# A change to a kernel

A Trainium2 kernel in raw Bass. Each change is traced through the code before it is run; then its result is given, and at the end why.

## The inputs

From the reference program:

~~~python
kernel_name = 'mk_adj_preln_d4_adj_r2_7baa1c'
~~~

The reference program's inputs, by name, type and shape:

~~~text
x: float32 [128, 64, 384]
adj: float32 [128, 64, 64]
L0_gnn_W_left: float32 [2, 384, 384]
L0_gnn_W_right: float32 [2, 384, 384]
L0_gnn_W_lin: float32 [2, 384, 384]
L0_gnn_b_lin: float32 [2, 384]
L0_gnn_ln_a: float32 [2, 384]
L0_gnn_ln_b: float32 [2, 384]
L1_gnn_Wq: float32 [384, 384]
L1_gnn_bq: float32 [384]
L1_gnn_Wk: float32 [384, 384]
L1_gnn_bk: float32 [384]
L1_gnn_Wv: float32 [384, 384]
L1_gnn_bv: float32 [384]
L1_gnn_beta: float32 []
L2_gnn_Wl: float32 [2, 384, 384]
L2_gnn_bl: float32 [2, 384]
L2_gnn_Ws: float32 [2, 384, 384]
L2_gnn_bs: float32 [2, 384]
L2_gnn_Wr: float32 [2, 384, 384]
L2_gnn_br: float32 [2, 384]
L2_gnn_ln_w: float32 [2, 384]
L2_gnn_ln_b: float32 [2, 384]
L3_gnn_Wq: float32 [384, 384]
L3_gnn_Wk: float32 [384, 384]
L3_gnn_Wv: float32 [384, 384]
L3_gnn_bv: float32 [384]
L3_gnn_Wo: float32 [384, 384]
L3_gnn_bo: float32 [384]
~~~

## The kernel

This version passes the check below. Parts that the changes do not touch are left out, as marked.

~~~python
import itertools
from contextlib import ExitStack
import numpy as np
import concourse.bass as bass
from concourse import mybir
F32 = mybir.dt.float32
F32R = mybir.dt.float32r
ALU = mybir.AluOpType
ACT = mybir.ActivationFunctionType
AX = mybir.AxisListType
P = 128
S = 64
H = 384
C = H // P
B = 128
T = 4
GT = T * P
NG = B * S // GT
HEADS = 12
HD = H // HEADS
HC = P // HD
PAIRS = HEADS // 2
LOOP = NG // 2 - 1
LEAD = 32
TEMPER = float(np.sqrt(H))
SCALE1 = 1.0 / float(np.sqrt(np.float32(HD)))
SCALE3 = H ** -0.5
UNBIAS = float(np.sqrt(H / (H - 1.0)))
MASKED = -9000000000000000.0
LN_EPS = 1e-5
(V_L0B0, V_L0B1, V_L0A0, V_L0A1, V_L0N0, V_L0N1, V_BQ, V_BK, V_BV, V_BL0, V_BL1, V_BS0, V_BS1, V_BR0, V_BR1,
 V_G0, V_G1, V_N0, V_N1, V_BV3, V_BO3) = range(21)
K_ID, K_SIDE, K_TRI = range(3)
PHASES = [
# ... lines 35 to 46 left out
COLS = [r for ph in PHASES for r in ph["cols"]]
class Group:
    def __init__(self, n, turn, p, lead=False):
        self.n, self.turn, self.p, self.lead = n, turn, p, lead
    def __add__(self, d):
        return Group(self.n, self.turn, self.p + d)
    @property
    def par(self):
        return self.p % 2
    @property
    def index(self):
        return self.turn * 2 + self.p
    @property
    def slot(self):
        return ((self.turn + self.p // 2) % 2) * 2 + self.p % 2
    @property
    def kind(self):
        return PHASES[self.n]["kind"]
    @property
    def third(self):
        return self.kind == "att3"
    @property
    def att(self):
        return self.kind.startswith("att")
    @property
    def norm(self):
        return PHASES[self.n]["norm"]
    @property
    def second(self):
        return PHASES[self.n]["second"]
class Steps:
    def __init__(self, sem):
        self.sem, self.per, self.base = sem, [], [LEAD]
    def at(self, g, k):
        per = self.per[g.n]
        return g.turn * (2 * per) + (g.p * per + k + 1 + self.base[g.n])
    def add_phase(self, per):
        self.per.append(per)
        self.base.append(self.base[-1] + NG * per)
class Loads:
    def __init__(self, sems):
        self.sems, self.base = sems, [1]
    def sem(self, g):
        return self.sems[g.par]
    def at(self, g):
        return g.turn * 16 + 16 * (g.p // 2 + 1 + self.base[g.n])
    def add_phase(self, used):
        self.base.append(self.base[-1] + (NG // 2 if used else 0))
def graph_layers(nc, x_in, adj, adj_q, adj_t, w_all, v_all, v_cols, beta, masks, x_mid, z_mid, out):
    x_view = [t.rearrange("(g t p) f -> g p t f", p=P, t=T) for t in (x_in, x_mid, z_mid, out)]
# ... lines 97 to 100 left out
    with ExitStack() as ctx:
        def sb(name, shape, dt=F32):
            return ctx.enter_context(nc.sbuf_tensor(name, shape, dt))
        def sem(name):
            return ctx.enter_context(nc.semaphore(name))
# ... lines 106 to 111 left out
        halfs = sb("halfs", [P, 2, T])
        x_ring = sb("x_ring", [P, 4, T, H])
        z_sb = sb("z_sb", [P, T, H])
        def f32r(first, *shape):
            view = fast[:, first:first + int(np.prod(shape))]
            names = "abcde"[:len(shape)]
            return view.rearrange(f"p ({' '.join(names)}) -> p {' '.join(names)}", **dict(zip(names, shape)))
        WM, HM = C * H, C * (GT + S)
# ... lines 120 to 133 left out
        v_x = sb("v_x", [P, T, 2, PAIRS, 2 * HD + 2])
        ROOM = 12352
        room = sb("room", [P, ROOM])
        psum = ctx.enter_context(nc.psum_tensor("psum", [P, 8, 512], F32))
        pp = [psum[:, b, :] for b in (0, 1)]
        s_bank, tp, ob = psum[:, 2:6, 0:C * S], psum[:, 6, 0:H], psum[:, 7, :]
        at = [0]
        SMALL_ATT = 4 * C * GT + 2 * HEADS * S + PAIRS * P + 2 * H + 16
        UPPER = SMALL_ATT + 8 * HEADS + 16
        SMALL = UPPER + T * H + 3 * T * S + 2 * T * S
        def take(*shape):
            n = int(np.prod(shape))
            view = room[:, at[0]:at[0] + n]
            at[0] += n
            assert at[0] <= ROOM, at[0]
            names = "abcde"[:len(shape)]
            if len(shape) == 1:
                return view
            return view.rearrange(f"p ({' '.join(names)}) -> p {' '.join(names)}",
                                  **dict(zip(names, shape)))
# ... lines 154 to 157 left out
        o_n = take(2, H)
        at[0] = SMALL_ATT
        mx, am, sums, rinv = (take(2, HEADS) for _ in range(4))
        at[0] = 0
        h_full = take(2, C, GT)
        n_T = take(C, T, 2, 2, S)
        lin = take(T, H + 1)
        y4 = take(T, H)
        at[0] = UPPER
        sides = take(T, 2, S)
        v_sb = take(T, 2, S)
        ut, et = take(T, S), take(T, S)
        d_k = take(T, S)
        at[0] = SMALL
        bstat4, bmv4 = take(T, 6), take(T, 2)
        root4, rden4, den4, scl4, nscl4 = (take(T) for _ in range(5))
        at[0] = 2 * C * GT
        lin_l = take(T, H)
        lin_s = take(T, H)
        c4 = take(T, H)
        y4c = c4
        at[0] = UPPER
        lin_r = take(T, H)
        es, dm, dj = take(T, S), take(T, S), take(T, S)
        d_x2 = take(2, T, S)
        at[0] = SMALL
        bstat4c, bmv4c = take(T, 6), take(T, 2)
        nmax4 = take(T)
        nms4, esum4, dsum4, diag4 = (take(2, T) for _ in range(4))
        rden4c, rsq4, vv4, scl4c, nscl4c = (take(T) for _ in range(5))
        lin3 = (lin_l, lin_s, lin_r)
        names = ("bn ag ve rstd nb z relu hi lo pp evac_t evac_n s stt mxr absr sub ex sm ri n0 tp pt av o "
                 "olo y xr xb bm bm2 aup alt t1 t2 t3 um nm dd dg dT dT2 cx cc bs ba rp rr vv sq dn rc nbb z1 m1 m2 m3 th mu ninth fs di").split()
        st = {n: Steps(sem(f"{n}_done")) for n in names}
        ld = {n: Loads([sem(f"{n}_even"), sem(f"{n}_odd")]) for n in "x_in z_in adj_in adj_in2 stored".split()}
        settled = sem("settled")
        boot, mask_in, par_in = sem("boot"), sem("mask_in"), sem("par_in")
        col_in, w_split = sem("col_in"), sem("w_split")
        w_in = [sem("w_in_even"), sem("w_in_odd")]
        v_set = sem("v_set")
        blocks_set = sem("blocks_set")
        init_done = sem("init_done")
        A = {n: s.at for n, s in st.items()}
        def done(ins, name):
            return ins.then_inc(st[name].sem, 1)
        def after(eng, name, g, k):
            eng.wait_ge(st[name].sem, A[name](g, k))
        def settle(eng):
            eng.sem_inc(settled, 1)
        def steps_of(ph):
            kind = ph["kind"]
            used = "th hi lo pp evac_n s ex tp " + {
                "gnn": "relu evac_t aup mu t3 dT cx bs ba rp sq dn rc nbb z1 ",
                "gcn": "relu ninth fs um nm dd dg sm di dT cx cc bs ba rp rr vv sq nbb z1 ",
                "att1": "evac_t stt mxr sub ri pt av o xr bm bm2 ",
                "att3": "evac_t stt mxr absr sub sm rc ri n0 pt av o olo y xb xr ",
            }[kind]
            used += "" if ph["norm"] else "bn ag ve rstd nb z "
            used += "m1 m2 xr " if ph["second"] else ""
            used = [name for name in used.split() if kind != "gnn" or name != "tp"]
            whole = "ve rstd nb bm bm2 " + {"gnn": "s mu t3 ex dT rp sq dn rc nbb",
                                            "gcn": "ninth s nm um dd dg sm di tp rp rr vv sq nbb"}.get(kind, "")
            per = {name: 0 if name not in used else C if name in ("relu", "hi", "lo", "th") else
                   1 if name in whole.split() else T for name in st}
# ... lines 222 to 231 left out
        for ph in PHASES:
            for name, per in steps_of(ph).items():
                st[name].add_phase(per)
            for name, loads in ld.items():
                loads.add_phase(bool(ph["norm"]) if name == "z_in" else ph["kind"] == "gnn" if name == "adj_in2" else True)
        def result_of(G):
            return "z1" if PHASES[G.n]["first"] else "xr"
        def sweep(eng, n, body, cross=None):
            for turn in range(LOOP):
                for p in (0, 1):
                    g = Group(n, turn, p)
                    body(g, g + 1, g + 2)
            g, h = Group(n, LOOP, 0), Group(n, LOOP, 1)
            if n + 1 == len(PHASES):
                body(g, h, None)
                body(h, None, None)
            else:
                lead = Group(n + 1, 0, 0, lead=True)
                body(g, h, lead)
                (cross or body)(h, lead, lead + 1)
        def rows(G):
            return rows_all[:, 0:5] if G.n % 2 == 0 else rows_all[:, 5:8]
        def w_slot(G, m):
            return (0, 1, 2)[m] if G.n % 2 == 0 else (3, 4, 5, 0)[m]
        def emptied(eng, X, c):
            after(eng, "lo" if X.att else "relu", X, c)
        def bank_of(G, slot):
            return pp[(G.p + 1 + slot) % 2]
        def turn_bank(F, c):
            slot = {"gnn": H_SLOT, "gcn": GH_SLOT, "att1": A1H_SLOT, "att3": A3H_SLOT}[F.kind][c]
            return bank_of(F, slot)
        T_SLOT, N_SLOT, H_SLOT = (0, 1, 2, 3, 4, 5), (6, 10, 11, 12), (7, 8, 9)
        def slot_of(j):
            return T_SLOT[j] if j < 2 * C else N_SLOT[j - 2 * C]
        A1_SLOT, A1H_SLOT = (0, 1, 2, 3, 4, 5, 7, 9, 11, 12), (6, 8, 10)
        A3_SLOT, A3H_SLOT, Y_SLOT = (0, 1, 2, 3, 5, 6, 8, 11, 13, 15), (7, 10, 12), (4, 9, 14, 16)
        def heads(u):
            return u.rearrange("p (i e d) -> p i e d", e=2, d=HD)
        G_SLOT, GH_SLOT = (0, 1, 2, 3, 4, 5, 6, 7, 11, 12, 13, 14), (8, 9, 10)
        def par_total(n):
            return 16 * sum(len(p["rows"]) for p in PHASES[:n + 1])
        def w_total(n):
            return sum(len(p["mats"]) for p in PHASES[:n + 1])
        block = ctx.enter_context(nc.Block())
        @block.sync
        def _(sp):
            def load_x(g, index):
                src = x_view[0 if g.n < 2 else 1]
                sp.wait_ge(ld["stored"].sem(g), ld["stored"].at(g + -4))
                sp.dma_start(x_ring[:, bass.ds(g.slot, 1)].rearrange("p a t f -> p (a t) f"),
                             src[bass.ds(index, 1)].rearrange("a p t f -> p (a t) f")).then_inc(
                                 ld["x_in"].sem(g), 16)
            def load_z(g, index):
                after(sp, "th", g + -1, C - 1)
                sp.dma_start(z_sb[:], x_view[2][bass.ds(index, 1)].rearrange("a p t f -> p (a t) f")).then_inc(
                    ld["z_in"].sem(g), 16)
            def load_adj(g, index):
                view = adjq_view if g.kind == "gnn" else adjc_view
                sp.dma_start(adjc[:, g.par], view[bass.ds(index, 1)].rearrange(
                    "a p t k -> p (a t) k")).then_inc(ld["adj_in"].sem(g), 16)
                if g.kind == "gnn":
                    sp.dma_start(biasc[:, g.par], adjt_view[bass.ds(index, 1)].rearrange(
                        "a p t q -> p (a t) q")).then_inc(ld["adj_in2"].sem(g), 16)
            def load_w(n, m):
                k = w_total(n - 1) + m
                if k >= 2:
                    sp.wait_ge(w_split, 2 * (k - 1))
                sp.dma_start(w_raw[:, k % 2], w_view[PHASES[n]["mats"][m]]).then_inc(w_in[k % 2], 16)
            def load_rows(n):
                for i, r in enumerate(PHASES[n]["rows"]):
                    sp.dma_start(rows(Group(n, 0, 0))[:, i], v_all[r:r + 1, :].to_broadcast([P, H])).then_inc(par_in, 16)
            def store(g):
                after(sp, result_of(g), g, T - 1)
                dst = x_view[2] if PHASES[g.n]["first"] else x_view[3] if g.n == len(PHASES) - 1 else x_view[1]
                sp.dma_start(dst[bass.ds(g.index, 1)].rearrange("a p t f -> p (a t) f"),
                             x_ring[:, bass.ds(g.slot, 1)].rearrange("p a t f -> p (a t) f")).then_inc(
                                 ld["stored"].sem(g), 16)
            def body(g, X, Z):
                if X and X.norm:
                    load_z(X, X.index)
                store(g)
                if X:
                    load_adj(X, X.index)
                if Z:
                    load_x(Z, Z.index)
            sp.wait_ge(boot, 1)
            sp.dma_start(x_ring[:, 0], x_view[0][0]).then_inc(ld["x_in"].sem(Group(0, 0, 0)), 16)
            sp.dma_start(mask[:], masks.rearrange("m p f -> p m f")).then_inc(mask_in, 16)
            sp.dma_start(beta_sb[:], beta.to_broadcast([P, 1])).then_inc(mask_in, 16)
            load_w(0, 0)
            load_w(0, 1)
            sp.wait_ge(init_done, 1)
            load_x(Group(0, 0, 1), 1)
            load_w(0, 2)
            for i, r in enumerate(COLS):
                sp.dma_start(cols_all[:, i], v_cols[r]).then_inc(col_in, 16)
            load_rows(0)
            for p in (0, 1):
                load_adj(Group(0, 0, p), p)
            for p in (2, 3):
                load_x(Group(0, 0, p), p)
            for n in range(len(PHASES)):
                for turn in range(LOOP - 1):
                    for p in (0, 1):
                        g = Group(n, turn, p)
                        body(g, g + 2, g + 4)
                more = n + 1 < len(PHASES)
                for k in range(4):
                    g = Group(n, LOOP - 1 + k // 2, k % 2)
                    nxt = Group(n + 1, 0, k) if more else None
                    if more and k == 0:
                        load_rows(n + 1)
                        load_w(n + 1, 0)
                        load_w(n + 1, 1)
                    body(g, g + 2 if k < 2 else Group(n + 1, 0, k - 2) if more else None, nxt)
                    if more and k == 1:
                        load_w(n + 1, 2)
                    if more and k == 2 and len(PHASES[n + 1]["mats"]) > 3:
                        load_w(n + 1, 3)
            for par in (0, 1):
                sp.wait_ge(ld["stored"].sems[par], 16 * ld["stored"].base[-1])
        @block.gpsimd
        def _(pool):
            for s in st.values():
                pool.sem_inc(s.sem, LEAD)
            for s in ld.values():
                for q in s.sems:
                    pool.sem_inc(q, 16)
            nc.gpsimd.memset(halfs[:, 0], 0.5).then_inc(boot, 1)
            nc.gpsimd.memset(halfs[:, 1], -0.5).then_inc(init_done, 1)
            pool.wait_ge(init_done, 1)
            pool.wait_ge(mask_in, 32)
            def norm_root(g):
                if g.norm:
                    return
                after(pool, "ve", g, 0)
                after(pool, "z", g, -1)
                done(nc.gpsimd.tensor_tensor(rstd[:], ve[:], halfs[:, 1], ALU.pow), "rstd")
            def n_sides(g):
                pool.wait_ge(ld["adj_in"].sem(g), ld["adj_in"].at(g))
                pool.wait_ge(ld["adj_in2"].sem(g), ld["adj_in2"].at(g))
                after(pool, "mu", g + -1, 0)
                after(pool, "dT", g + -1, 0)
                side = mask[:, K_SIDE].rearrange("p (s k) -> p s k", k=S)
                done(nc.gpsimd.tensor_tensor(sides[:, :, 0], biasc[:, g.par],
                                             side[:, 0].unsqueeze(1).to_broadcast([P, T, S]), ALU.mult), "aup")
                done(nc.gpsimd.tensor_tensor(sides[:, :, 1], adjc[:, g.par],
                                             side[:, 1].unsqueeze(1).to_broadcast([P, T, S]), ALU.mult), "aup")
            def n_keep_d(g):
                after(pool, "ex", g, 0)
                after(pool, "cx", g + -1, 1)
                after(pool, "aup", g, 1)
                done(nc.gpsimd.tensor_tensor(d_k, et, biasc[:, g.par], ALU.mult), "dT")
            def n_sigma(g):
                after(pool, "ba", g, T - 1)
                after(pool, "dn", g + -1, 0)
                done(nc.gpsimd.tensor_tensor(root4, bmv4[:, :, 1], halfs[:, 0], ALU.pow), "sq")
            def affine(g, t):
                y_t, r = (y4, 1) if g.kind == "gnn" else (y4c, 3)
                after(pool, "z1", g, t)
                done(nc.gpsimd.tensor_tensor(y_t[:, t], y_t[:, t], rows(g)[:, r], ALU.mult), "m1")
                after(pool, "m1", g, t)
                done(nc.gpsimd.tensor_tensor(y_t[:, t], y_t[:, t], rows(g)[:, r + 1], ALU.add), "m2")
            def n_body(g, F, X):
                if F:
                    n_sides(F)
                n_sigma(g)
                if X:
                    norm_root(X)
                if g.second:
                    for t in range(T):
                        affine(g, t)
                if F:
                    n_keep_d(F)
            def a_shift(g, t):
                b = t % 2
                after(pool, "mxr", g, t)
                if g.third:
                    after(pool, "absr", g, t)
                done(nc.gpsimd.tensor_tensor(s_sb[:, b], s_sb[:, b], mx[:, b].unsqueeze(2).to_broadcast([P, HEADS, S]),
                                             ALU.subtract), "sub")
            def a_weigh(g, t):
                b = t % 2
                if g.third:
                    after(pool, "ri", g, t)
                    done(nc.gpsimd.tensor_tensor(s_sb[:, b], s_sb[:, b],
                                                 rinv[:, b].unsqueeze(2).to_broadcast([P, HEADS, S]),
                                                 ALU.mult), "n0")
            def a_add(g, t):
                x_t = x_ring[:, bass.ds(g.slot, 1), t].rearrange("p a f -> p (a f)")
                if t == 0:
                    pool.wait_ge(ld["x_in"].sem(g), ld["x_in"].at(g))
                    after(pool, "z", g, T - 1)
                if g.third:
                    settle(pool)
                    done(nc.gpsimd.tensor_tensor(x_t, x_t, rows(g)[:, 1], ALU.add), "xb")
                else:
                    after(pool, "o", g, t)
                    settle(pool)
                    done(nc.gpsimd.tensor_tensor(x_t, x_t, o_n[:, t % 2], ALU.add), "xr")
# ... lines 432 to 448 left out
            def c_attend(G):
                pool.wait_ge(ld["adj_in"].sem(G), ld["adj_in"].at(G))
                after(pool, "ex", G, T - 1)
                entry = G.lead and G.n == 3
                if not entry:
                    after(pool, "tp", G + -1, 0)
                    after(pool, "sm", G + -1, 0)
                done(nc.gpsimd.tensor_tensor(dm, es, adjc[:, G.par], ALU.mult), "dd")
                after(pool, "dd", G, 0)
                if not entry:
                    after(pool, "di", G + -1, 0)
                eye = mask[:, K_TRI, S:2 * S].unsqueeze(1).to_broadcast([P, T, S])
                done(nc.gpsimd.tensor_tensor(dj, dm, eye, ALU.mult), "dg")
            def c_sigma(g):
                after(pool, "vv", g, 0)
                after(pool, "nbb", g + -1, 0)
                after(pool, "z1", g + -1, T - 1)
                done(nc.gpsimd.tensor_tensor(scl4c, vv4, halfs[:, 1], ALU.pow), "sq")
            def c_body(g, F, X):
                if X:
                    norm_root(X)
                if F:
                    c_attend(F)
                c_sigma(g)
                if g.second:
                    for t in range(T):
                        affine(g, t)
            def to_att(g, F, X):
                (n_sigma if g.kind == "gnn" else c_sigma)(g)
                norm_root(X)
                for t in range(T):
                    affine(g, t)
                a_shift(F, 0)
                a_shift(F, 1)
                a_weigh(F, 0)
            def to_gcn(g, F, X):
                a_shift(g, 2)
                norm_root(X)
                a_add(g, 0)
                a_shift(g, 3)
                a_add(g, 1)
                a_add(g, 2)
                c_attend(F)
                a_add(g, 3)
            first = Group(0, 0, 0)
            norm_root(first)
            norm_root(first + 1)
            nc.gpsimd.memset(lin[:, :, H:H + 1], 1.0).then_inc(blocks_set, 1)
            pool.wait_ge(blocks_set, 1)
            pool.wait_ge(par_in, par_total(0))
            n_sides(first)
            n_keep_d(first)
            nc.gpsimd.memset(v_x[:], 0.0).then_inc(v_set, 1)
            pool.wait_ge(v_set, 1)
            for e in (0, 1):
                nc.gpsimd.memset(v_x[e * S:(e + 1) * S, :, :, :, 2 * HD + e:2 * HD + e + 1], 1.0).then_inc(v_set, 1)
            pool.wait_ge(v_set, 3)
            for n in range(len(PHASES)):
                pool.wait_ge(par_in, par_total(n))
                sweep(pool, n, *((n_body,), (n_body, to_att), (a_body, to_gcn), (c_body,), (c_body, to_att), (a_body,))[n])
        @block.tensor
        def _(pe):
            pe.wait_ge(boot, 1)
            pe.wait_ge(mask_in, 32)
            ident = mask[:, K_ID]
            def split_ready(G, m):
                if G.lead:
                    pe.wait_ge(w_split, 2 * (w_total(G.n - 1) + m + 1))
            def turn(X, c, dst):
                if c == 0:
                    if X.norm:
                        pe.wait_ge(ld["z_in"].sem(X), ld["z_in"].at(X))
                    else:
                        after(pe, "z", X, T - 1)
                by_half = dst.rearrange("p (i a b k) -> p i b a k", i=2, a=2, b=2)
                for t in range(T):
                    mm = nc.tensor.transpose(by_half[:, t // 2, t % 2] if X.kind == "gnn" else dst[:, t * P:(t + 1) * P],
                                             z_sb[:, t, c * P:(c + 1) * P], ident)
                done(mm, "th")
            def project(G, dst, m, c_out=None, row=None):
# ... lines 529 to 541 left out
            def n_turn(F, X):
                for c in range(C):
                    if c == 0:
                        after(pe, "evac_t", F, 2 * C - 1)
                    elif c == 1:
                        after(pe, "evac_n", F, 0)
                    else:
                        emptied(pe, X, 0)
                    turn(X, c, turn_bank(F, c))
            def n_part(F, j, X):
                if j == 0:
                    after(pe, "lo", F, C - 1)
                if j < 2:
                    if F.lead and F.n == 0:
                        after(pe, "relu", F, 2 - j)
                    else:
# ... lines 558 to 574 left out
            def n_score(G):
                after(pe, "evac_t", G, 2 * C - 1)
                after(pe, "mu", G + -1, 0)
                for t in range(T):
                    for c in range(C):
                        for a in (0, 1):
                            mm = nc.tensor.matmul(
                                psum[a * S:(a + 1) * S, 2, t * P:(t + 1) * P],
                                h_full[:, G.par, c, t * P + a * S:t * P + (a + 1) * S],
                                n_T[:, c, t, a].rearrange("p s k -> p (s k)"), start=(c == 0), stop=(c == C - 1))
                done(mm, "s")
# ... lines 586 to 598 left out
            def n_body(g, F, X):
                if F:
                    n_part(F, 0, X)
                n_mix(g)
                if F:
                    for j in range(1, 2 * C + 1):
                        n_part(F, j, X)
                    n_score(F)
                    if X:
                        n_turn(F, X)
                    for j in range(2 * C + 1, 2 * C + T):
                        n_part(F, j, X)
            def a_turn(F, X, c):
                if c == 0:
                    after(pe, "evac_t", F, 4)
                elif F.third:
                    after(pe, *(("evac_n", F, 0) if c == 1 else (("lo", X, 1) if X.att else ("relu", X, 1))))
                else:
                    emptied(pe, X, c - 1)
                turn(X, c, turn_bank(F, c))
# ... lines 619 to 662 left out
            def a_score(g, t):
# ... lines 664 to 681 left out
                done(mm, "s")
            def a_turn_p(g, t, half):
                if half == 0:
                    after(pe, "n0" if g.third else "ex", g, t)
                after(pe, "pt", g, 2 * t + half - 1)
                for i in range(3):
                    u = 2 * (3 * half + i)
                    mm = nc.tensor.transpose(tp[:, i * P:(i + 1) * P],
                                             s_sb[:, t % 2, u:u + 2].rearrange("p h k -> p (h k)"), ident)
                done(mm, "tp")
# ... lines 692 to 733 left out
                def part(j):
                    if F:
                        a_part(F, j, X)
                def turn_next(c):
                    if X:
                        a_turn(F, X, c)
# ... lines 740 to 778 left out
            def c_turn(F, X, c):
                if c < 2:
                    after(pe, "evac_n", F, 6 + c)
                else:
                    emptied(pe, X, 0)
                turn(X, c, turn_bank(F, c))
# ... lines 785 to 813 left out
            def c_turn_d(G):
                after(pe, "dd", G, 0)
                after(pe, "dT", G + -1, 2)
                for t in range(T):
                    for a in (0, 1):
                        mm = nc.tensor.matmul(psum[a * S:(a + 1) * S, 3, t * S:(t + 1) * S], dm[:, t],
                                              ident[:, a * S:(a + 1) * S], start=True, stop=True)
                done(mm, "tp")
            def upper(g, t, a, first):
                r = slice(a * S, (a + 1) * S)
                return nc.tensor.matmul(psum[r, 4 + t, 0:H], d_x2[r, 0, t], lin_l[r, t], start=first,
                                        stop=not first, skip_group_check=True)
            def lower(g, t, a, first):
                r = slice((1 - a) * S, (2 - a) * S)
                return nc.tensor.matmul(psum[a * S:(a + 1) * S, 4 + t, 0:H], d_x2[r, 1, t],
                                        lin_r[r, (t - 1 + a) % T], start=first, stop=not first, skip_group_check=True)
# ... lines 830 to 863 left out
            def to_att(g, F, X):
# ... lines 865 to 870 left out
                a_turn(F, X, 1)
                pe.wait_ge(v_set, 3)
                a_score(F, 0)
                a_part(F, 7, X)
# ... lines 875 to 925 left out
        def _(act):
            act.wait_ge(boot, 1)
            def cols(G):
                return cols_all[:, COLS.index(PHASES[G.n]["cols"][0]):]
            def normed(g, *ts):
                if g.norm:
                    return
                for t in ts:
                    if t == 0:
                        after(act, "nb", g, 0)
                        after(act, "th", g + -1, C - 1)
                    settle(act)
                    done(nc.scalar.activation(z_sb[:, t], x_ring[:, bass.ds(g.slot, 1), t].rearrange(
                        "p a f -> p (a f)"), ACT.Identity, bias=negb[:, t:t + 1], scale=rstd[:, t:t + 1]), "z")
            def take_h(F, X, c):
                after(act, "th", X, c)
                src = turn_bank(F, c)
                if X.att:
                    done(nc.scalar.activation(h_hi2[X.par][:, c], src, ACT.Relu), "hi")
                elif X.norm:
                    done(nc.scalar.activation(h_full[:, X.par, c], src, ACT.Relu, bias=cols(X)[:, 1, c:c + 1],
                                              scale=cols(X)[:, 0, c:c + 1]), "relu")
                else:
                    done(nc.scalar.activation(h_full[:, X.par, c], src, ACT.Relu), "relu")
            def n_keep(G, j):
                after(act, "pp", G, j)
                side, c = divmod(j, C)
                done(nc.scalar.activation(n_T[:, c, :, :, side].rearrange("p t a k -> p (t a) k"),
                                          bank_of(G, slot_of(j)).rearrange("p (b k) -> p b k", k=S),
                                          ACT.Identity), "evac_t")
            def n_exps(G):
                after(act, "t3", G, 0)
                after(act, "dT", G + -1, 0)
                done(nc.scalar.activation(et, ut, ACT.Exp, scale=1.0 / TEMPER), "ex")
# ... lines 960 to 976 left out
                def keep(*js):
                    for j in js:
                        if F:
                            n_keep(F, j)
# ... lines 981 to 994 left out
            def a_keep(G, j):
                after(act, "pp", G, j)
                if G.lead and j == 0:
                    act.wait_ge(st["cx"].sem, st["cx"].base[G.n])
                m, c = divmod(j, C)
                dst = (k_T, q_T)[m][:, G.par, c]
                src = bank_of(G, (A3_SLOT if G.third else A1_SLOT)[j])
                if G.third:
                    ins = nc.scalar.activation(dst, src, ACT.Identity)
                else:
                    ins = nc.scalar.activation(dst, src, ACT.Identity, bias=cols(G)[:, m, c:c + 1])
                done(ins, "evac_t")
            def a_exps(g, t):
                after(act, "sub", g, t)
                done(nc.scalar.activation(s_sb[:, t % 2], s_sb[:, t % 2], ACT.Exp), "ex")
            def a_keep_p(g, t, half):
                after(act, "tp", g, 2 * t + half)
                after(act, "av", g, t - 1)
                done(nc.scalar.activation(p_T[:, 3 * half:3 * half + 3].rearrange("p i q -> p (i q)"), tp,
                                          ACT.Identity), "pt")
            def a_keep_o(g, t):
                if g.third:
                    after(act, "av", g, t)
                    after(act, "y", g, t - 2)
                    done(nc.scalar.activation(o_hi[:, t % 2], ob[:, 0:H], ACT.Identity), "o")
            def a_body(g, F, X):
                def turned(j):
                    if F:
                        a_keep(F, j)
                def norms(*ts):
                    if X:
                        normed(X, *ts)
                def tops(c):
                    if X:
                        take_h(F, X, c)
# ... lines 1030 to 1058 left out
            def c_exps(G):
                for t in range(T):
                    if t == 0:
                        after(act, "um", G, 0)
                        after(act, "dd", G + -1, 0)
                        after(act, "rp", G + -2, 0)
                    done(nc.scalar.activation(es[:, t], psum[:, 2, t * S:(t + 1) * S], ACT.Exp, scale=1.0 / TEMPER,
                                              bias=nms4[:, G.par, t:t + 1], accum_out=esum4[:, G.par, t:t + 1]), "ex")
            def ninth_graph(G):
                after(act, "lo", G, C - 1)
                nc.scalar.activation(h_hi9[G.par][:, :, GT:], h_hi9[G.par][:, :, 0:S].bitcast(F32), ACT.Identity)
                done(nc.scalar.activation(h_lo9[G.par][:, :, GT:], h_lo9[G.par][:, :, 0:S].bitcast(F32),
                                          ACT.Identity), "ninth")
            def c_body(g, F, X):
                if F:
                    ninth_graph(F)
                if X:
                    normed(X, 0, 1, 2, 3)
                if F:
                    c_exps(F)
                scaled(g, 0, 1, 2, 3)
                if X:
                    for c in range(C):
                        take_h(F, X, c)
# ... lines 1083 to 1095 left out
                    take_h(F, X, c)
                a_exps(F, 0)
            def to_gcn(g, F, X):
                a_keep_p(g, 0, 0)
                a_exps(g, 1)
                ninth_graph(F)
                a_keep_p(g, 0, 1)
                normed(X, 0)
                a_keep_p(g, 1, 0)
                a_exps(g, 2)
                a_keep_p(g, 1, 1)
                normed(X, 1, 2, 3)
                a_keep_p(g, 2, 0)
                a_exps(g, 3)
                a_keep_p(g, 2, 1)
                c_exps(F)
                for c in range(C):
                    take_h(F, X, c)
                a_keep_p(g, 3, 0)
                a_keep_p(g, 3, 1)
            lead = Group(0, 0, 0, lead=True)
            normed(lead, 0, 1, 2, 3)
            for c in range(C):
                take_h(lead + 1, lead, c)
            for j in range(2 * C):
                n_keep(lead, j)
            normed(lead + 1, 0, 1, 2, 3)
            for c in range(C):
                take_h(lead, lead + 1, c)
            n_exps(lead)
            act.wait_ge(col_in, 16 * len(COLS))
            for n in range(len(PHASES)):
                sweep(act, n, *((n_body,), (n_body, to_att), (a_body, to_gcn), (c_body,), (c_body, to_att), (a_body,))[n])
        @block.vector
        def _(dve):
            dve.wait_ge(boot, 1)
            dve.wait_ge(mask_in, 32)
            def stats_of(g, *halves):
                if g.norm:
                    return
                for half in halves:
                    if half == 0:
                        dve.wait_ge(ld["x_in"].sem(g), ld["x_in"].at(g))
                        after(dve, "ag", g, -1)
                        settle(dve)
                    for t in (2 * half, 2 * half + 1):
                        done(nc.vector.bn_stats(stats[:, t], x_ring[:, bass.ds(g.slot, 1), t].rearrange(
                            "p a f -> p (a f)")), "bn")
                    if half == 1:
                        after(dve, "bn", g, T - 1)
                        after(dve, "nb", g, -1)
                        settle(dve)
                        for t in range(T):
                            done(nc.vector.bn_aggr(mv[:, t], stats[:, t]), "ag")
                        after(dve, "ag", g, T - 1)
                        after(dve, "rstd", g, -1)
                        done(nc.vector.tensor_scalar(ve[:], mv[:, :, 1], LN_EPS, None, ALU.add), "ve")
            def shift_of(g):
                if g.norm:
                    return
                after(dve, "rstd", g, 0)
                after(dve, "z", g, -1)
                done(nc.vector.scalar_tensor_tensor(out=negb[:], in0=mv[:, :, 0], scalar=-1.0, in1=rstd[:],
                                                    op0=ALU.mult, op1=ALU.mult), "nb")
            def split_h(F, X, c):
                hi, lo = h_hi2[X.par][:, c], h_lo2[X.par][:, c]
                if X.att:
                    after(dve, "hi", X, c)
                    done(nc.vector.scalar_tensor_tensor(out=lo, in0=turn_bank(F, c), scalar=0.0, in1=hi.bitcast(F32),
                                                        op0=ALU.max, op1=ALU.subtract), "lo")
                else:
                    src = h_full[:, X.par, c]
                    after(dve, "relu", X, c)
                    done(nc.vector.tensor_copy(hi, src), "hi")
                    after(dve, "hi", X, c)
                    done(nc.vector.tensor_tensor(lo, src, hi.bitcast(F32), ALU.subtract), "lo")
            def split_w(n, *ms):
                for m in ms:
                    k = w_total(n - 1) + m
                    g = Group(n, 0, 0)
                    raw, hi, lo = w_raw[:, k % 2], w_hi[w_slot(g, m)], w_lo[w_slot(g, m)]
                    dve.wait_ge(w_in[k % 2], 16 * (k // 2 + 1))
                    if m == 3:
                        dve.wait_ge(st["pp"].sem, st["pp"].base[n])
                    nc.vector.tensor_copy(hi[:], raw).then_inc(w_split, 1)
                    dve.wait_ge(w_split, 2 * k + 1)
                    nc.vector.tensor_tensor(lo[:], raw, hi[:].bitcast(F32), ALU.subtract).then_inc(w_split, 1)
            def next_w(F, X, *ms):
                if X and X.lead:
                    split_w(X.n, *[m for m in ms if m < 2])
                elif F and F.lead:
                    split_w(F.n, *[m for m in ms if m >= 2 and m < len(PHASES[F.n]["mats"])])
            def add_x(g, *ts):
                for t in ts:
                    if not g.second:
                        return
                    x_t = x_ring[:, bass.ds(g.slot, 1), t].rearrange("p a f -> p (a f)")
                    if t == 0:
                        dve.wait_ge(ld["x_in"].sem(g), ld["x_in"].at(g))
                    after(dve, "m2", g, t)
                    settle(dve)
                    done(nc.vector.scalar_tensor_tensor(out=x_t, in0=(y4 if g.kind == "gnn" else y4c)[:, t], scalar=0.0,
                                                        in1=x_t, op0=ALU.max, op1=ALU.add), "xr")
            def n_nat(G, t):
                if G.lead and t == 0:
                    dve.wait_ge(par_in, par_total(G.n))
                after(dve, "pp", G, 2 * C + t)
                after(dve, "cx", G + -1, 1)
                done(nc.vector.tensor_tensor(lin[:, t, 0:H], bank_of(G, slot_of(2 * C + t))[:, 0:H], rows(G)[:, 0],
                                             ALU.add), "evac_n")
# ... lines 1206 to 1219 left out
            def n_scale(g):
                after(dve, "sq", g, 0)
                after(dve, "rp", g, 0)
                after(dve, "rc", g + -1, 0)
                done(nc.vector.scalar_tensor_tensor(out=den4, in0=root4, scalar=UNBIAS, in1=rden4, op0=ALU.mult,
                                                    op1=ALU.add), "dn")
                after(dve, "dn", g, 0)
                after(dve, "z1", g + -1, T - 1)
                done(nc.vector.reciprocal(scl4, den4), "rc")
                after(dve, "rc", g, 0)
                done(nc.vector.scalar_tensor_tensor(out=nscl4, in0=bmv4[:, :, 0], scalar=-1.0, in1=scl4,
                                                    op0=ALU.mult, op1=ALU.mult), "nbb")
            def n_scores(G):
                after(dve, "s", G, 0)
                after(dve, "aup", G, 1)
                after(dve, "t3", G + -1, 0)
                done(nc.vector.tensor_tensor(v_sb.rearrange("p t s k -> p (t s k)"), psum[:, 2, :],
                                             sides.rearrange("p t s k -> p (t s k)"), ALU.mult), "mu")
                after(dve, "mu", G, 0)
                after(dve, "ex", G + -1, 0)
                done(nc.vector.tensor_tensor(ut, v_sb[:, :, 0], v_sb[:, :, 1], ALU.add), "t3")
            def n_body(g, F, X):
                def nat(*ts):
                    for t in ts:
                        if F:
                            n_nat(F, t)
# ... lines 1246 to 1266 left out
            def a_nat(g, t):
                if g.lead and t == 0:
                    dve.wait_ge(par_in, par_total(g.n))
                    dve.wait_ge(v_set, 3)
                after(dve, "pp", g, 2 * C + t)
                after(dve, "av", g + -1, t)
# ... lines 1273 to 1281 left out
            def a_bias(g):
                if g.third:
                    return
                dve.wait_ge(ld["adj_in"].sem(g), ld["adj_in"].at(g))
                if g.lead:
                    dve.wait_ge(st["dT"].sem, st["dT"].base[g.n])
# ... lines 1288 to 1295 left out
            def a_soft(g, t):
                b = t % 2
                third = g.third
                if t == 0 and third:
                    dve.wait_ge(ld["adj_in"].sem(g), ld["adj_in"].at(g))
                bias = adjc if third else biasc
                after(dve, "s", g, t)
# ... lines 1303 to 1314 left out
            def a_sums(g, t):
                b = t % 2
                if g.third:
                    after(dve, "ex", g, t)
                    done(nc.vector.tensor_reduce(sums[:, b], s_sb[:, b], AX.X, ALU.add), "sm")
                    after(dve, "sm", g, t)
                    done(nc.vector.reciprocal(sums[:, b], sums[:, b]), "rc")
                    after(dve, "rc", g, t)
                    done(nc.vector.scalar_tensor_tensor(out=rinv[:, b], in0=am[:, b], scalar=0.0,
                                                        in1=sums[:, b], op0=ALU.is_gt, op1=ALU.mult), "ri")
# ... lines 1325 to 1341 left out
            def a_add_x(g, t):
                if not g.third:
                    return
                x_t = x_ring[:, bass.ds(g.slot, 1), t].rearrange("p a f -> p (a f)")
                after(dve, "xb", g, t)
                after(dve, "y", g, t)
                src = bank_of(g + 1, Y_SLOT[t])[:, 0:H]
                done(nc.vector.tensor_tensor(x_t, src, x_t, ALU.add), "xr")
            def a_body(g, F, X):
                def low(c):
                    if X:
                        split_h(F, X, c)
                def nat(t):
                    if F:
                        a_nat(F, t)
# ... lines 1357 to 1392 left out
            def c_nat(G, i):
                if G.lead and i == 0:
                    dve.wait_ge(par_in, par_total(G.n))
                m, t = divmod(i, T)
                after(dve, "pp", G, i)
                if m == 1:
                    after(dve, "cc", G + -1, T - 1)
                else:
                    after(dve, "cx", G + -1, 1)
                done(nc.vector.tensor_tensor(lin3[m][:, t], bank_of(G, G_SLOT[i])[:, 0:H], rows(G)[:, m], ALU.add),
                     "evac_n")
# ... lines 1404 to 1433 left out
            def c_scale(g):
                after(dve, "sq", g, 0)
                after(dve, "z1", g + -1, T - 1)
                done(nc.vector.scalar_tensor_tensor(out=nscl4c, in0=bmv4c[:, :, 0], scalar=-1.0, in1=scl4c,
                                                    op0=ALU.mult, op1=ALU.mult), "nbb")
            def c_top(G):
                after(dve, "s", G, 0)
                after(dve, "um", G + -1, 0)
                done(nc.vector.tensor_reduce(nmax4, psum[:, 2, 0:T * S].rearrange("p (t k) -> p t k", k=S), AX.X,
                                             ALU.max, negate=True), "nm")
                after(dve, "nm", G, 0)
                after(dve, "ex", G + -2, T - 1)
                done(nc.vector.tensor_scalar(nms4[:, G.par], nmax4, 1.0 / TEMPER, None, ALU.mult), "um")
            def c_sums(G):
                after(dve, "dd", G, 0)
                after(dve, "rp", G + -2, 0)
                done(nc.vector.tensor_reduce(dsum4[:, G.par], dm, AX.X, ALU.add), "sm")
                after(dve, "dg", G, 0)
                after(dve, "cc", G + -2, T - 1)
                done(nc.vector.tensor_reduce(diag4[:, G.par], dj, AX.X, ALU.add), "di")
            def c_keep_d(G, side):
                after(dve, "tp", G, 0)
                d_T = psum[:, 3, 0:T * S].rearrange("p (t k) -> p t k", k=S)
                if side == 0:
                    done(nc.vector.tensor_tensor(d_x2[:, 0], d_T, mask[:, K_TRI, 0:S].unsqueeze(1).to_broadcast(
                        [P, T, S]), ALU.mult), "dT")
                    return
                below = mask[:, K_SIDE, S:2 * S].unsqueeze(1).to_broadcast([P, T, S])
                top, low = slice(0, S), slice(S, 2 * S)
                for src, dst in ((top, low), (low, top)):
                    done(nc.vector.tensor_tensor(d_x2[dst, 1], d_T[src], below[src], ALU.mult), "dT")
            def c_body(g, F, X):
                def nat(*js):
                    for j in js:
                        if F:
                            c_nat(F, j)
                def turned(c):
                    if X:
                        split_h(F, X, c)
# ... lines 1473 to 1515 left out
            def to_att(g, F, X):
# ... lines 1517 to 1527 left out
                shift_of(X)
                split_w(F.n, 2)
                add_x(g, 0, 1, 2, 3)
                a_bias(F)
                if F.third:
                    split_w(F.n, 3)
                split_h(F, X, 0)
                a_nat(F, 0)
# ... lines 1536 to 1543 left out
            def to_gcn(g, F, X):
                def nat(*js):
                    for j in js:
                        c_nat(F, j)
# ... lines 1548 to 1557 left out
                nat(4)
                a_keep_o(g, 1)
                nat(5)
                split_w(F.n, 2)
                nat(6)
                c_top(F)
                nat(7)
                a_keep_o(g, 2)
                split_h(F, X, 0)
                split_h(F, X, 1)
                c_sums(F)
                nat(8)
                split_h(F, X, 2)
                nat(9)
                c_keep_d(F, 0)
                c_keep_d(F, 1)
                a_keep_o(g, 3)
                nat(10, 11)
            lead = Group(0, 0, 0, lead=True)
            stats_of(lead, 0, 1)
            shift_of(lead)
            stats_of(lead + 1, 0, 1)
            split_w(0, 0)
            for c in range(C):
                split_h(lead + 1, lead, c)
            shift_of(lead + 1)
            split_w(0, 1, 2)
            n_nat(lead, 0)
            n_scores(lead)
            for c in range(C):
                split_h(lead, lead + 1, c)
            for t in (1, 2, 3):
                n_nat(lead, t)
            for n in range(len(PHASES)):
                sweep(dve, n, *((n_body,), (n_body, to_att), (a_body, to_gcn), (c_body,), (c_body, to_att), (a_body,))[n])
def _masks():
    m = np.zeros((3, P, P), np.float32)
    m[K_ID] = np.eye(P)
    q, k = np.arange(P)[:, None] % S, np.arange(S)[None, :]
    m[K_SIDE] = np.concatenate([k <= q, k > q], axis=1)
    m[K_TRI] = np.concatenate([k < q, k == q], axis=1)
    return m
def kernel(**inputs):
    import numpy as _np
    import concourse.bacc as _bacc
    from concourse import mybir as _mybir
    from concourse.bass_utils import run_bass_kernel_spmd as _run
# ... lines 1605 to 1607 left out
    for l in (0, 1):
        mats += [a["L0_gnn_W_left"][l], a["L0_gnn_W_right"][l], a["L0_gnn_W_lin"][l].T]
    by_pair = _np.arange(H).reshape(PAIRS, 2, HD).transpose(1, 0, 2).reshape(-1)
    mats += [a["L1_gnn_Wq"], a["L1_gnn_Wk"], a["L1_gnn_Wv"][:, by_pair]]
    for l in (0, 1):
# ... lines 1613 to 1621 left out
    arrays = {
        "x_in": _np.ascontiguousarray(a["x"].reshape(B * S, H)),
        "adj": _np.ascontiguousarray(a["adj"]),
        "adj_q": _np.ascontiguousarray(by_half),
# ... lines 1626 to 1633 left out
    args = [nc.dram_tensor(k, v.shape, _mybir.dt.from_np(v.dtype), kind="ExternalInput").ap()
            for k, v in arrays.items()]
    args += [nc.dram_tensor(k, (B * S, H), _mybir.dt.float32, kind="Internal").ap() for k in ("x_mid", "z_mid")]
    args.append(nc.dram_tensor("out_0", (B * S, H), _mybir.dt.float32, kind="ExternalOutput").ap())
# ... lines 1638 to 1641 left out
~~~

## The check

Each version is built for the chip and then run in the instruction-level simulator with its race detector on. The run must end, and the outputs must be finite and agree with the reference within bounds. A version can fail by a data race, a semaphore race, a deadlock, NaN or inf, wrong values, a read of memory that it has not written, or a refusal by the build. The simulator fills memory that was never written with NaN and refuses most reads of bytes that still belong to an earlier tile. The race detector takes semaphore waits and drains, with what follows from them, as order. Queue order serves between TensorE's matmuls and transposes, except in the row-tile case below; on another engine it does not order a compute instruction's write after an earlier compute instruction's read, whatever the distance. It also counts as data races, when nothing orders them, two engines on one PSUM bank and 32-partition quadrant, reads included; two matmuls from different row tiles of one tiling mode into one bank and quadrant; and two Pool instructions in which different Q7 cores both read or both write the same 16 partitions, the cores being counted from each operand's start partition. A wait on an engine's compute instruction covers its earlier compute instructions. Most reads of SBUF or PSUM bytes last written under another tensor's name are refused, padding included.

## Change 1, to the kernel above

~~~diff
--- before.py
+++ after.py
@@ -197,6 +197,8 @@
         v_set = sem("v_set")
         blocks_set = sem("blocks_set")
         init_done = sem("init_done")
+        x_half = sem("x_half")
+        warm = sem("warm")
         A = {n: s.at for n, s in st.items()}
         def done(ins, name):
             return ins.then_inc(st[name].sem, 1)
@@ -315,7 +317,8 @@
                 if Z:
                     load_x(Z, Z.index)
             sp.wait_ge(boot, 1)
-            sp.dma_start(x_ring[:, 0], x_view[0][0]).then_inc(ld["x_in"].sem(Group(0, 0, 0)), 16)
+            sp.dma_start(x_ring[:, 0, 0:2], x_view[0][0][:, 0:2]).then_inc(x_half, 16)
+            sp.dma_start(x_ring[:, 0, 2:4], x_view[0][0][:, 2:4]).then_inc(ld["x_in"].sem(Group(0, 0, 0)), 16)
             sp.dma_start(mask[:], masks.rearrange("m p f -> p m f")).then_inc(mask_in, 16)
             sp.dma_start(beta_sb[:], beta.to_broadcast([P, 1])).then_inc(mask_in, 16)
             load_w(0, 0)
@@ -360,6 +363,11 @@
             nc.gpsimd.memset(halfs[:, 0], 0.5).then_inc(boot, 1)
             nc.gpsimd.memset(halfs[:, 1], -0.5).then_inc(init_done, 1)
             pool.wait_ge(init_done, 1)
+            nc.gpsimd.memset(v_x[:], 0.0).then_inc(v_set, 1)
+            pool.wait_ge(v_set, 1)
+            for e in (0, 1):
+                nc.gpsimd.memset(v_x[e * S:(e + 1) * S, :, :, :, 2 * HD + e:2 * HD + e + 1], 1.0).then_inc(v_set, 1)
+            pool.wait_ge(v_set, 3)
             pool.wait_ge(mask_in, 32)
             def norm_root(g):
                 if g.norm:
@@ -498,11 +506,6 @@
             pool.wait_ge(par_in, par_total(0))
             n_sides(first)
             n_keep_d(first)
-            nc.gpsimd.memset(v_x[:], 0.0).then_inc(v_set, 1)
-            pool.wait_ge(v_set, 1)
-            for e in (0, 1):
-                nc.gpsimd.memset(v_x[e * S:(e + 1) * S, :, :, :, 2 * HD + e:2 * HD + e + 1], 1.0).then_inc(v_set, 1)
-            pool.wait_ge(v_set, 3)
             for n in range(len(PHASES)):
                 pool.wait_ge(par_in, par_total(n))
                 sweep(pool, n, *((n_body,), (n_body, to_att), (a_body, to_gcn), (c_body,), (c_body, to_att), (a_body,))[n])
@@ -1114,6 +1117,9 @@
                 a_keep_p(g, 3, 0)
                 a_keep_p(g, 3, 1)
             lead = Group(0, 0, 0, lead=True)
+            act.wait_ge(init_done, 1)
+            nc.scalar.activation(z_sb[:, 0, 0:T], halfs[:, 1], ACT.Identity).then_inc(warm, 1)
+            act.wait_ge(warm, 1)
             normed(lead, 0, 1, 2, 3)
             for c in range(C):
                 take_h(lead + 1, lead, c)
@@ -1129,13 +1135,16 @@
         @block.vector
         def _(dve):
             dve.wait_ge(boot, 1)
-            dve.wait_ge(mask_in, 32)
             def stats_of(g, *halves):
                 if g.norm:
                     return
                 for half in halves:
+                    opening = g.n == 0 and g.index == 0
+                    if half == 0 and opening:
+                        dve.wait_ge(x_half, 16)
+                    if half == (1 if opening else 0):
+                        dve.wait_ge(ld["x_in"].sem(g), ld["x_in"].at(g))
                     if half == 0:
-                        dve.wait_ge(ld["x_in"].sem(g), ld["x_in"].at(g))
                         after(dve, "ag", g, -1)
                         settle(dve)
                     for t in (2 * half, 2 * half + 1):
@@ -1576,10 +1585,11 @@
             lead = Group(0, 0, 0, lead=True)
             stats_of(lead, 0, 1)
             shift_of(lead)
+            split_w(0, 0)
             stats_of(lead + 1, 0, 1)
-            split_w(0, 0)
             for c in range(C):
                 split_h(lead + 1, lead, c)
+            dve.wait_ge(mask_in, 32)
             shift_of(lead + 1)
             split_w(0, 1, 2)
             n_nat(lead, 0)
~~~

### Trace

1. Hunks in order.
- a: new semaphores `x_half` and `warm`.
- b: the first load of `x_ring[:, 0]` becomes two DMAs, tiles 0:2 on `x_half` and tiles 2:4 on `x_in_even`.
- c/d: the `v_x` memsets and `v_set` waits move to the head of the Pool stream, after `init_done`.
- e: a ScalarE activation reads `halfs[:, 1]` and writes `z_sb[:, 0, 0:T]`, between waits on `init_done` and `warm`.
- f: `dve.wait_ge(mask_in, 32)` leaves the DVE head. `stats_of` waits on `x_half` for the opening group and moves its `x_in` wait to half 1.
- g: `split_w(0, 0)` moves ahead of `stats_of(lead + 1, 0, 1)`. The `mask_in` wait returns after the first `split_h` loop.

2. Split load. Each half is [128, 2, 384] fp32 with contiguous runs of 1536 bytes, and both sides have the same shape. `x_in_even` starts at 16 from the Pool preset, ordered before the DMA by `sp.wait_ge(boot, 1)`. For group (0,0,0), `at` = 0 + 16·(0+1+1) = 32, which is the preset plus one DMA, and it is still one DMA. Later counts are unchanged: (0,0,2) needs 48. That load is issued after `init_done` and `load_w(0, 2)`, which waits on `w_split >= 2`. `w_split` is posted by DVE after `stats_of(lead, 0, 1)`, so it follows the wait for 32 and cannot fill that count early.

3. `x_half` gets one increment of 16 and is waited on for 16. Can `opening` be true again? It needs n = 0 and index = turn·2 + p = 0. In the sweep, X = g + 2 has index ≥ 2, and `lead + 1` has index 1. Only the prologue call meets it.

4. Opening readers on DVE. Half 0 waits on `x_half >= 16`, then `bn_stats` reads t = 0, 1. Half 1 waits on `x_in_even >= 32`, then reads t = 2, 3. Both reads are covered. For other groups the test is `half == 0`, as before.

5. Other readers of slot 0. Does `x_in_even >= 32` alone ever have to stand for tiles 0:2?
- ScalarE `normed(lead, ...)` waits on `nb` at t = 0. `nb` comes from `shift_of`, on DVE after both DMA waits, so the order follows through.
- `load_x` into slot 0 for (0,0,4) waits on `stored` of group 0. `store` waits on the group's result, far behind the prologue.
- `scaled` is not printed. It sits on ScalarE after `normed(lead)`, whose wait already covers both DMAs.

6. `v_x` move. `v_x` is its own tensor, not a view of `room`, so no earlier tenant matters. The memsets keep their own waits: `v_set >= 1` between the zero fill and the two ones-columns, and `v_set >= 3` after them. The two ones-memsets write partitions 0–63 at column 64 and partitions 64–127 at column 65, which are disjoint bytes in disjoint partitions. The earlier neighbour writes `halfs[:, 1]` and is closed by `pool.wait_ge(init_done, 1)`. The later neighbour, `norm_root`, follows the `v_set >= 3` wait. Consumers still wait on `v_set >= 3` in `a_nat` and in the PE `to_att`. The removed block takes away only `v_set` waits after `n_keep_d(first)`. The next `n_sides` and `n_keep_d` carry their own waits on `dT` and `mu`.

7. Warm-up activation. `halfs[:, 1]` is [128, 4] fp32 and is written by the memset that posts `init_done`, which ScalarE waits on. The output `z_sb[:, 0, 0:4]` is [128, 4] in SBUF, a legal operand. `act.wait_ge(warm, 1)` orders this write before `normed(lead)` overwrites `z_sb[:, 0]`. PE reads `z_sb` only after `z`, so the −0.5 values are never consumed. The prologue issues no `load_z`, and later ones wait on `th`, which follows `z`. Pool's read of `halfs[:, 1]` is a read beside a read in SBUF.

8. Moved mask wait. Which DVE instructions now precede it? They are `stats_of`, `shift_of(lead)`, `split_w` and `split_h`, all printed, and none reads `mask` or `beta_sb`. Everything else on DVE follows the wait. The two DMAs on `mask_in` are waited on at the full 32.

9. Reordered `split_w(0, 0)`. It waits on `w_in[0] >= 16`. That is posted by `load_w(0, 0)`, with k = 0 and no wait before it. The third load on that semaphore, k = 2, waits on `w_split >= 2`, so 16 is met by one DMA only. `stats_of(lead + 1)` needs `x_in_odd >= 32` from `load_x(Group(0,0,1))`, which needs only `boot` and `init_done`. Its waits on `ag`, `nb` and `rstd` are unchanged. No cycle forms, because Pool's `mask_in` wait depends on SP alone.

10. Weighing. No fault was found in the printed lines. The riskiest new access is the read of `x_ring[:, 0, 0:2]`, now outside the `x_in` count. It is closed by `dve.wait_ge(x_half, 16)` for DVE, and through `after(act, "nb", g, 0)` for ScalarE. Next is the warm-up write to `z_sb`, closed by `act.wait_ge(warm, 1)`. The version is expected to pass.

Verdict before the run: it passes the check (chance of passing: 88 in 100).

### Result

The version failed with a semaphore race.

~~~text
SemaphoreRace: SP (I-78) increments semaphore 163:x_in_odd from 32 to 48 and is not ordered after DVE (I-29775)'s wait for it >= 32, which can be met by SP (I-61) (incremented it to 32) and also by this update: on hardware the wait may pass after either.
~~~

## Trying a fix

SP I-78 is the load of Group(0, 0, 3), raising `x_in_odd` from 32 to 48. I-61 is the load of Group(0, 0, 1): preset 16 plus 16. DVE I-29775 is the wait for 32 in `stats_of(lead + 1, 0, 1)`. Before I-78, SP holds only at `w_split >= 2`, in `load_w(0, 2)`. Hunk g moved `split_w(0, 0)`, which posts that 2, ahead of the DVE wait, so I-78 is ordered neither after the wait nor after I-61's completion. Step 2 checked only `x_in_even`, whose wait still precedes the split. A repair can supply either order. An SP wait for `x_in_odd` at 32 before the second pair of loads does, and unlike moving `split_w(0, 0)` back it keeps the reorder. No other printed count lost its order this way.

~~~diff
--- before.py
+++ after.py
@@ -332,4 +332,5 @@
             for p in (0, 1):
                 load_adj(Group(0, 0, p), p)
+            sp.wait_ge(ld["x_in"].sem(Group(0, 0, 1)), ld["x_in"].at(Group(0, 0, 1)))
             for p in (2, 3):
                 load_x(Group(0, 0, p), p)
~~~

The new wait evaluates to 16·(0+1+1) = 32, which the preset and the load of Group(0, 0, 1) supply alone, so it cannot block forever. The increment to 48 then follows every increment that the DVE wait counted, and SP's own wait. `x_in_even` stays ordered through `w_split`. No count or space changes. The remaining risk is a second race hidden by the first, perhaps in lines left out, which weighs little. Chance of passing: 90 in 100.

The patched version passed the check.

The pass confirms that the new wait closes the reported race; the patched version was not run on a chip. The patch cures the fault and keeps the reorder. It gives up an overlap: the p = 2 load, which needs no such order, is also held until group 1 has landed. "SP holds only at `w_split >= 2`" is false: SP also waits on `boot`, `init_done` and `stored`, none of which supplies the order.

## Why change 1 failed

The message and the pass bear out one rule: an increment that a `>=` wait did not count, but that could also help to meet it, must be ordered after that wait, or after the increments that the wait counted. Before the change, program order on DVE gave the first. The Trainium skill, "DMA: Bandwidth & Descriptors", agrees: with two DMAs in flight on one semaphore, the later one's completions can fill the count. A chip could read slot 1 of `x_ring` stale, timing permitting (not run).

The trace in hindsight. Step 9 went wrong. It said that `stats_of(lead + 1)` "needs `x_in_odd >= 32` from `load_x(Group(0,0,1))`" and then asked only whether the wait could be met and whether a cycle formed, not whether a second DMA could contribute to that count.

Step 2 had put the right question to `x_in_even`, and its answer holds. The same question was never put to `x_in_odd`, although the loop `for p in (2, 3)` loads on both semaphores. Listing SP's waits between the p = 1 and p = 3 loads would have shown it: apart from `w_split >= 2`, there are only `stored` values of 16, met by the preset.

Step 10's "No fault was found" and its ranking of risks follow from that gap. Two smaller slips did not change the conclusions: step 9 calls the k = 2 load the third on `w_in[0]`, but it is the second, after k = 0; and step 6 gives `n_keep_d` waits on `dT` and `mu`, but those are in `n_sides`, while `n_keep_d` waits on `ex`, `cx` and `aup`.

To carry over. When a change moves a semaphore's producer earlier in an engine's stream, list every wait on that semaphore elsewhere and what it used to cover. For each DMA semaphore shared by successive loads, check that the next load is still issued after the consumer's wait for the previous count, or after the loads which that count includes have landed.
